# A change to a kernel

A Trainium2 kernel in raw Bass. Each change is traced through the code before it is run; then its result is given, and at the end why.

## The inputs

The reference program's inputs, by name, type and shape:

~~~text
x: float32 [6250, 256]
src: int32 [200000]
dst: int32 [200000]
edge_attr_96: float32 [200000, 96]
L0_gnn_u: float32 [8, 64]
L0_gnn_W1: float32 [608, 1024]
L0_gnn_b1: float32 [1024]
L0_gnn_W2: float32 [1024, 256]
L0_gnn_b2: float32 [256]
L0_mix_W_qkv: float32 [256, 768]
L0_mix_b_qkv: float32 [768]
L0_mix_W_out: float32 [256, 256]
L0_mix_b_out: float32 [256]
L0_ffn_attention_mask: float32 [8, 1, 1, 512]
L0_ffn_wr: float32 [256, 1]
L0_ffn_br: float32 [1]
L0_ffn_w1: float32 [256, 1024]
L0_ffn_b1: float32 [1024]
L0_ffn_w2: float32 [1024, 256]
L0_ffn_b2: float32 [256]
~~~

## The kernel

This version passes the check below. Parts that the changes do not touch are left out, as marked.

~~~python
import numpy as np
import concourse.bass as bass
from concourse import mybir
from concourse.alu_op_type import AluOpType as ALU
from contextlib import ExitStack
ACT = mybir.ActivationFunctionType
f32 = mybir.dt.float32
i32 = mybir.dt.int32
f32r = mybir.dt.float32r
FMAX = float(np.finfo(np.float32).max)
P = 128
NODES, NF = 6250, 256
EDGES, EF = 200000, 96
HID = 1024
GF = 64
TILES = -(-NODES // P)
GT = 4
GROUPS = TILES // GT
LAST = NODES - (TILES - 1) * P
# ... lines 20 to 27 left out
SEL = NODES // 2 - 1
STILES = -(-SEL // P)
SGROUPS = STILES // GT
SLAST = SEL - (STILES - 1) * P
TAIL = 3 * EF - 2 * P
AW = 2 * P + 3 * TAIL
# ... lines 34 to 36 left out
BATCH = 7
EPS = 1e-5
KF = NF // P
DIG = 15
DTOP = 7
ROUNDS = 7
LB = 512
LBLOCKS = -(-STILES * P // LB)
LT = LB // P
KH = HID // P
YROW = NF + 8
TR = 3 * TAIL + 2
# ... lines 49 to 60 left out
def build(nc, x, dstp, edges, u, W1, b1, W2, b2, Wqkv, bqkv, Wout, bout, wr, br, w1, fb1, w2, fb2, out):
    dram = lambda n, s, d=f32: nc.dram_tensor(n, s, d).ap()
    xT_d = dram("xT_d", (GROUPS + 1, P, KF, GT * P))
# ... lines 64 to 66 left out
    base_d = dram("base_d", (NODES, NF))
    att_d = dram("att_d", (NODES, NF))
    yrow_d = dram("yrow_d", (NODES, YROW))
    keep = ExitStack()
    with keep:
        ksb = lambda n, s, d=f32: keep.enter_context(nc.sbuf_tensor(n, s, d))
# ... lines 73 to 79 left out
        idx = ksb("idx", [P, 3, TILES], i32)
        iHead, iTail, iScan = (idx[:, i, :] for i in range(3))
        ic = [ksb(f"ic{i}", [P, 3, GT], i32) for i in range(2)]
# ... lines 83 to 87 left out
        wgt = ksb("wgt", [P, TILES])
# ... lines 89 to 91 left out
        s_out = keep.enter_context(nc.semaphore("d_out"))
# ... lines 93 to 99 left out
        with ExitStack() as ctx:
# ... lines 101 to 172 left out
            wrb = sb("wrb", [P, NF + 1])
            tailT = sb("tailT", [TR, GT * P], f32r)
# ... lines 175 to 307 left out
            s_fs = sem("s_fs")
# ... lines 309 to 313 left out
            s_t2 = sem("s_t2")
# ... lines 315 to 351 left out
            s_A = sem("b_A")
            s_ah = sem("b_ah")
# ... lines 354 to 407 left out
            psA, psH, psO = psT, psQ + psKx, [psR, psC]
            psN, psP, psL, psI = psT[0], psT[1], [psR, psC], psKx[1]
            psY, psG, psF = psT, psQ + psKx, [psR, psC]
# ... lines 411 to 419 left out
            def gather_raw(e, nt, rows, done):
                for t in range(nt):
                    for i, to in enumerate((graw[e][0:rows, t, 0:4, :], graw[e][0:rows, t, 4:8, :])):
                        nc.gpsimd.indirect_dma_start(
# ... lines 424 to 432 stand in the diff
                    engine.wait_ge(s_g0[t], 16)
                elif t == 0:
                    engine.wait_ge(s_g[g % 2], 16 * GT * ((g - 1) // 2) + 16 * chosen(g)[0])
# ... lines 436 to 439 left out
            def gather_scan(e, nt, rows, done):
                for t in range(nt):
                    nc.gpsimd.indirect_dma_start(
                        out=grow[e][0:rows, t, :], out_offset=None, in_=scan_d,
                        in_offset=bass.IndirectOffsetOnAxis(ap=ic[e][0:rows, 2, t:t + 1], axis=0)).then_inc(done, 16)
            bs = dcur[:, 0:GT * NF].bitcast(f32).rearrange("p (t f) -> p t f", t=GT)
# ... lines 446 to 457 stand in the diff
            block = ctx.enter_context(nc.Block())
            @block.sync
            def _(sp):
# ... lines 461 to 491 left out
                for c in range(36, CHUNKS):
# ... lines 493 to 501 left out
                    elif c == 42:
                        for i in range(3):
                            sp.dma_start(rW1t[i * TAIL:(i + 1) * TAIL, :], W1[4 * P:4 * P + TAIL, :]).then_inc(s_wl[5], 16)
                        sp.dma_start(ub[0:GF, :], W1[NF + 3 * EF:NF + 3 * EF + GF, :]).then_inc(s_wl[5], 16)
# ... lines 506 to 533 stand in the diff
                    with sp.Fori(1, 5) as h:
                        for e in range(2):
                            turn(h * 2 + e, e)
# ... lines 537 to 547 left out
            def _(pool):
                nc.gpsimd.memset(ident[:, :], 0.0).then_inc(s_id, 1)
                pool.wait_ge(s_id, 1)
                nc.gpsimd.affine_select(out=ident[:, :], in_=ident[:, :], compare_op=ALU.not_equal, fill=1.0, base=0,
                                        pattern=[[-1, P]], channel_multiplier=1).then_inc(s_const, 1)
# ... lines 553 to 589 left out
                nc.gpsimd.indirect_dma_start(out=fix[:, :], out_offset=None, in_=scan_d,
                                             in_offset=bass.IndirectOffsetOnAxis(ap=fixi[:, 0:1], axis=0)).then_inc(s_fix, 16)
# ... lines 592 to 616 stand in the diff
                    add_attention(0, 0, 32)
# ... lines 618 to 649 stand in the diff
                        gather(g)
                    for g in range(SGROUPS + 1):
                        scatter(g)
                        if g + 2 <= SGROUPS:
                            gather(g + 2)
                    pool.wait_ge(s_out, 16 * STILES)
                last_network()
            @block.vector
            def _(dve):
# ... lines 659 to 876 left out
                def repair():
# ... lines 878 to 880 left out
# ... lines 881 to 889 stand in the diff
                        each = lambda s_: s_[r, cols].rearrange("p (t o) -> p t o", o=1)
                        if part == 0:
                            if isinstance(g, int) and g == 0:
# ... lines 893 to 914 left out
# ... lines 915 to 921 stand in the diff
# ... lines 922 to 925 left out
                            nc.vector.tensor_tensor(agg[r, ts, 2 * EF:3 * EF], asum, each(rcnt).broadcast_to([rows, nt, EF]), ALU.mult).then_inc(s_as, 1)
                            for i in range(2):
                                lo = 3 * EF + i * TAIL
# ... lines 929 to 965 stand in the diff
# ... lines 966 to 971 left out
# ... lines 972 to 978 stand in the diff
# ... lines 979 to 984 left out
# ... lines 985 to 1008 stand in the diff
# ... lines 1009 to 1012 left out
# ... lines 1013 to 1018 stand in the diff
                        aggregates_low(0, t)
                    def turn(g, e, h):
                        nxt = not isinstance(g, int) or g < GROUPS
                        for m in range(KH):
                            relu_low(g, m)
                            if m < 5 and nxt:
# ... lines 1025 to 1041 stand in the diff
                        variances(g)
                    for g in range(2):
                        turn(g, g, 0)
                    with dve.Fori(1, 5) as h:
                        for e in range(2):
# ... lines 1047 to 1056 stand in the diff
                    ins.then_inc(s_cv, 1)
                    dve.wait_ge(s_cv, nc_[0])
                def selection_constants():
                    dve.wait_ge(s_iota, 4)
                    cstep(nc.vector.tensor_copy(num[:, :], numi[:, :]))
                    cstep(nc.vector.tensor_scalar(dtop[:, :], num[:, 0:DTOP], float(1 << 28), None, ALU.mult))
                    for i in range(ROUNDS):
                        cstep(nc.vector.tensor_scalar(digs[:, i, :], num[:, :], float(1 << (24 - 4 * i)), None, ALU.mult))
                    cstep(nc.vector.tensor_scalar(offs[:, :], num[:, 0:LBLOCKS], -float(LB), float(LB), ALU.mult, ALU.add))
                    cstep(nc.vector.tensor_copy(cand[:, 0:DTOP], dtop[:, :]))
                    cstep(nc.vector.tensor_scalar(valid[:, :], node[:, :], float(NODES), None, ALU.is_lt))
                    cstep(nc.vector.tensor_scalar(outside[:, :], valid[:, :], 1.0, None, ALU.subtract))
                    cstep(nc.vector.memset(cnt[:, :], 0.0))
                    cstep(nc.vector.memset(within[:, :, :], 1.0))
                    cstep(nc.vector.memset(within[:, 1, 0:1], 0.0))
                    cstep(nc.vector.memset(rank[:, 0:1], 0.0))
                    cstep(nc.vector.memset(rows_[:, P:P + 1], float(P)))
                    cstep(nc.vector.memset(rows_[0:1, P:P + 1], 0.0))
                    cstep(nc.vector.tensor_copy(tri_b[:, :], tri[:, :]))
                    cstep(nc.vector.tensor_copy(ones_b[:, :], ones[:, :]))
                node_stage()
                def selection():
# ... lines 1079 to 1127 left out
                    cstep(nc.vector.tensor_scalar(cumT[:, :], offs[0:TILES, :], psP[0:TILES, 3 * P:3 * P + 1], None, ALU.add))
# ... lines 1129 to 1138 stand in the diff
                        nc.vector.tensor_scalar(step_[:, b * LB:(b + 1) * LB], rf[0:TILES, :], cumT[:, b:b + 1], None, ALU.is_ge).then_inc(s_step, 1)
                    def ranked(b):
# ... lines 1141 to 1143 left out
                        nc.vector.scalar_tensor_tensor(below[b % 2][:, :], psL[b % 2][:, :], -float(b * LB), rf[:, :], ALU.add, ALU.is_le).then_inc(s_cmp, 1)
# ... lines 1145 to 1159 left out
                def last_network():
                    dve.wait_ge(s_fl, 9)
                    for g in range(SGROUPS + 1):
                        nt, rows = chosen(g)
                        n = slice(0, nt * rows)
                        for m in range(KH):
# ... lines 1166 to 1187 stand in the diff
                            nc.vector.scalar_tensor_tensor(res, psF[k % 2][0:rows, NF:2 * NF], gate, res, ALU.mult, ALU.add).then_inc(s_z, 1)
                            dve.wait_ge(s_z, written(g, t) - 1)
                            nc.vector.scalar_tensor_tensor(zo[0:rows, t, :], psF[k % 2][0:rows, 0:NF], gate, res, ALU.mult, ALU.add).then_inc(s_z, 1)
                            if t + 2 < after:
# ... lines 1192 to 1196 left out
            def _(act):
# ... lines 1198 to 1314 left out
                def turn(g):
                    nt, rows = shape(g)
                    after = shape(g + 1)[0] if g < GROUPS else 0
                    for t in range(GT):
                        if g >= 2:
                            keys(g - 2, t)
                        if t < nt:
                            squares(g, t)
                            base_rows(g, t)
                        if t + 2 < nt:
                            node_columns(g, t + 2)
                        for i in MIDDLE.get((g, t), ()):
                            middle(i)
                        for i in FINE.get((g, t), ()):
                            fine(i)
                    if g + 2 <= GROUPS:
                        nt2, rows2 = shape(g + 2)
                        act.dma_start(xg[g % 2][0:rows2, 0:nt2, :], x_group(g + 2, nt2, rows2)).then_inc(s_xg[g % 2], 16)
                    if g >= 1:
                        act.wait_ge(s_qTo, g * 16)
                    for t in range(GT):
                        if t < after:
                            normalise(g + 1, t)
                        if t < nt:
                            act.wait_ge(s_trq, g * GT + t + 1)
                            nc.scalar.copy(qT[:, :, t * P:t * P + rows],
                                           psT[(nt + t) % 2][:, 0:2 * P].rearrange("p (c n) -> p c n", c=KF)[:, :, 0:rows]).then_inc(s_evq, 1)
                    for t in range(min(after, 2)):
                        node_columns(g + 1, t)
                    act.wait_ge(s_evq, g * GT + nt)
                    act.dma_start(qT_d[bass.ds(g, 1), :, :, 0:nt * rows].rearrange("o p c n -> p (o c) n"), qT[:, :, 0:nt * rows]).then_inc(s_qTo, 16)
# ... lines 1346 to 1428 left out
                for e in range(2):
                    act.dma_start(xTr[e][:, :, :], xT_d[e:e + 1, :, :, :].rearrange("o p c n -> p (o c) n")).then_inc(s_ld[e], 16)
                    for to, src in ((bg[e], base_d), (tg[e], att_d)):
                        act.dma_start(to[:, :, :], src[e * GT * P:(e + 1) * GT * P, :].rearrange("(t p) f -> p t f", p=P)).then_inc(s_lb[e], 16)
                weights(GROUPS)
                def node_stage():
# ... lines 1435 to 1477 stand in the diff
                    nc.scalar.copy(xTs[0][:, :, :], xTr[0][:, :, :]).then_inc(s_xh, 1)
                    high_parts(0, 0, 0)
                    for g in range(2):
                        turn(g, g, 0)
                    with act.Fori(1, 5) as h:
                        for e in range(2):
                            turn(h * 2 + e, e, h)
# ... lines 1485 to 1491 stand in the diff
                    act.wait_ge(s_fw[0], 16)
                    nc.scalar.copy(F1[0][:, :, :], rF1[:, :, :]).then_inc(s_fh, 1)
                    act.wait_ge(s_fw[1], 48)
                    nc.scalar.copy(F2w[:, :, 0, :], rF2[:, :, :]).then_inc(s_fh, 1)
                    act.wait_ge(s_iota, 2)
                    nc.scalar.copy(rf[:, :], ri[:, :]).then_inc(s_fh, 1)
                    for i in range(8):
                        act.wait_ge(s_fp, i + 1)
                        o = psW[i % 4][:, :]
                        nc.scalar.copy(low_piece(i)[1], o if i < 4 else o.rearrange("p (m n) -> p m n", n=NF)).then_inc(s_fl, 1)
                    act.wait_ge(s_fp, 9)
                    nc.scalar.copy(f2b[:, :], psC[:, 0:NF]).then_inc(s_fl, 1)
                    nc.scalar.activation(gf[0][:, 0:1], ones[:, 0:1], ACT.Gelu_apprx_tanh)
                def last_network():
                    def y_high(g):
                        nt, rows = chosen(g)
# ... lines 1508 to 1516 stand in the diff
                        n = nt * rows
                        for m in range(KH):
# ... lines 1519 to 1522 left out
                            nc.scalar.activation(gf[m % 4][:, 0:n], psG[m % 4][:, 0:n], ACT.Gelu_apprx_tanh, bias=f1c[:, m:m + 1]).then_inc(s_ge, 1)
# ... lines 1524 to 1530 stand in the diff
                        if g < SGROUPS:
# ... lines 1532 to 1535 left out
            def _(pe):
# ... lines 1537 to 1613 left out
                def turn(g):
                    nt, rows = shape(g)
                    after = shape(g + 1)[0] if g < GROUPS else 0
                    for t in range(nt):
                        queries_and_keys(g, t)
                        base(g, t)
                        if t + 2 < nt:
                            transpose_nodes(g, t + 2)
                    for step_, t in (("k", 0), ("q", 0), ("q", 1), ("k", 1), ("q", 2), ("q", 3), ("k", 2), ("x", 0), ("x", 1), ("k", 3)):
                        if step_ == "k" and g >= 2:
                            key_products(g - 2, t)
                        elif step_ == "q" and t < nt:
                            transpose_queries(g, t)
                        elif step_ == "x" and t < after:
                            transpose_nodes(g + 1, t)
# ... lines 1629 to 1723 left out
                    tail_part(i)
# ... lines 1725 to 1755 stand in the diff
                    def hidden(g, begun=0):
                        pe.wait_ge(s_xl, g + 1)
                        for m in range(KH):
                            if m >= begun:
# ... lines 1760 to 1769 stand in the diff
                            ins = split_wide(nc, o, [h_[:, m, cols] for h_ in hT], W2w[:, m, :, :], m == 0, m == KH - 1)
# ... lines 1771 to 1779 stand in the diff
                    pe.wait_ge(s_wlo, LOWS + 4)
                    pe.wait_ge(s_xl, 1)
                    for m in range(4):
                        hidden_nodes(0, m)
# ... lines 1784 to 1791 stand in the diff
                def selection():
                    def low_product(i):
                        hi, _, raw = low_piece(i)
# ... lines 1795 to 1825 left out
                def last_network():
                    def transposes(g, tiles):
# ... lines 1828 to 1844 stand in the diff
# ... lines 1845 to 1858 left out
                    for g in range(SGROUPS + 1):
                        nt, rows = chosen(g)
                        for m in range(2 if g == 0 else 0, KH):
                            hidden(g, m)
                        after = chosen(g + 1)[0] if g < SGROUPS else 0
# ... lines 1864 to 1870 stand in the diff
# ... lines 1871 to 1874 left out
                            ins.then_inc(s_f, 1)
# ... lines 1876 to 1901 left out
~~~

## The check

Each version is built for the chip and then run in the instruction-level simulator with its race detector on. The run must end, and the outputs must be finite and agree with the reference within bounds. A version can fail by a data race, a semaphore race, a deadlock, NaN or inf, wrong values, a read of memory that it has not written, or a refusal by the build. The simulator fills memory that was never written with NaN and refuses most reads of bytes that still belong to an earlier tile.

## Change 1, to the kernel above

~~~diff
--- before.py
+++ after.py
@@ -424,9 +424,10 @@
                             out=to.rearrange("p i f -> p (i f)"), out_offset=None, in_=raw_v,
                             in_offset=bass.IndirectOffsetOnAxis(ap=ic[e][0:rows, i, t:t + 1], axis=0)).then_inc(done, 16)
             def gather_chosen(g, t, done):
+                k = place(g) + t
                 nc.gpsimd.indirect_dma_start(
-                    out=yg[g % 2][0:chosen(g)[1], t, :], out_offset=None, in_=yrow_d,
-                    in_offset=bass.IndirectOffsetOnAxis(ap=lst[0:chosen(g)[1], g * GT + t:g * GT + t + 1], axis=0)).then_inc(done, 16)
+                    out=yg[g % 2][0:rows_at(k), t, :], out_offset=None, in_=yrow_d,
+                    in_offset=bass.IndirectOffsetOnAxis(ap=lst[0:rows_at(k), k:k + 1], axis=0)).then_inc(done, 16)
             FIRST = {2: (0,), 3: (1,), 4: (2,), 5: (3,)}
             def wait_chosen(engine, g, t):
                 if g == 0:
@@ -446,12 +447,22 @@
             qT1 = dprv[:, 0:KF * GT * P].bitcast(f32).rearrange("p (c n) -> p c n", c=KF)
             sq = (qT, qT1, xT, kc[:, 0:KF, :])
             stage = (bs, k2[0], xn[0][:, :, 0:NF], xn[1][:, :, 0:NF])
+            def part_of(g):
+                return (2, P) if isinstance(g, int) and g == GROUPS else (3, P) if isinstance(g, int) and g == GROUPS - 1 else (GT, P)
+            def begin(g):
+                return TILES - 2 if isinstance(g, int) and g == GROUPS else g * GT
+            def odd(g, t):
+                return (t + (TILES - 2 if isinstance(g, int) and g == GROUPS else 0)) % 2
             def shape(g):
                 return (1, LAST) if isinstance(g, int) and g == GROUPS else (GT, P)
             def chosen(g):
-                return (1, SLAST) if g == SGROUPS else (GT, P)
+                return (2, P) if g == SGROUPS else (3, P) if g == SGROUPS - 1 else (GT, P)
+            def place(g):
+                return STILES - 2 if g == SGROUPS else g * GT
+            def rows_at(k):
+                return SLAST if k == STILES - 1 else P
             def written(g, t):
-                return g * (3 * GT) + chosen(g)[0] + 2 * (t + 1)
+                return place(g) * 3 + chosen(g)[0] + 2 * (t + 1)
             def x_group(g, nt, rows):
                 return x[bass.ds(g * GT * P, nt * rows), :].rearrange("(t p) f -> p t f", p=rows)
             xs = [xn[0][:, :, 0:NF], xn[1][:, :, 0:NF], q2, k2[0]]
@@ -506,28 +517,36 @@
                         sp.dma_start(ub[GF:GF + 1, :], b1.rearrange("(a b) -> a b", a=1)).then_inc(s_wl[5], 16)
                 def node_stage():
                     def load(g, e):
-                        nt, rows = shape(g)
+                        nt, rows = part_of(g)
                         n = nt * rows
+                        if isinstance(g, int) and g == GROUPS:
+                            for t, (o, lo, n) in enumerate(((GROUPS - 1, (GT - 1) * P, P), (GROUPS, 0, LAST))):
+                                r0 = (begin(g) + t) * P
+                                sp.dma_start(xTr[e][:, :, t * P:t * P + n], xT_d[o:o + 1, :, :, lo:lo + n].rearrange("o p c n -> p (o c) n")).then_inc(s_ld[e], 16)
+                                sp.dma_start(bg[e][0:n, t, :], base_d[r0:r0 + n, :]).then_inc(s_lb[e], 16)
+                                sp.dma_start(tg[e][0:n, t, :], att_d[r0:r0 + n, :]).then_inc(s_lb[e], 16)
+                            return
                         sp.dma_start(xTr[e][:, :, 0:n], xT_d[bass.ds(g, 1), :, :, 0:n].rearrange("o p c n -> p (o c) n")).then_inc(s_ld[e], 16)
                         sp.dma_start(bg[e][0:rows, 0:nt, :],
                                      base_d[bass.ds(g * GT * P, n), :].rearrange("(t p) f -> p t f", p=rows)).then_inc(s_lb[e], 16)
                         sp.dma_start(tg[e][0:rows, 0:nt, :],
                                      att_d[bass.ds(g * GT * P, n), :].rearrange("(t p) f -> p t f", p=rows)).then_inc(s_lb[e], 16)
                     def store(g):
-                        nt, rows = shape(g)
+                        nt, _ = part_of(g)
                         for t in range(nt):
-                            r0 = bass.ds(g * GT * P + t * P, rows)
-                            sp.wait_ge(s_res, g * GT + t + 1)
+                            rows = LAST if isinstance(g, int) and g == GROUPS and t == 1 else P
+                            r0 = bass.ds(begin(g) * P + t * P, rows)
+                            sp.wait_ge(s_res, begin(g) + t + 1)
                             sp.dma_start(out[r0, :], xres[0:rows, t, :]).then_inc(s_st, 16)
-                            sp.wait_ge(s_fin, g * (GT * NFIN) + t * NFIN + NFIN)
+                            sp.wait_ge(s_fin, begin(g) * NFIN + t * NFIN + NFIN)
                             sp.dma_start(yrow_d[r0, :], yr[0:rows, t, :]).then_inc(s_st, 16)
                     def turn(g, e):
-                        nt, rows = shape(g)
+                        nt, rows = part_of(g)
                         if not isinstance(g, int) or g >= 1:
                             store(g - 1)
                         if not isinstance(g, int) or g + 2 <= GROUPS:
                             sp.wait_ge(s_xl, g + 1)
-                            sp.wait_ge(s_x2, g * (2 * GT) + 2 * nt)
+                            sp.wait_ge(s_x2, begin(g) * 2 + 2 * nt)
                             load(g + 2, e)
                     for g in range(2):
                         turn(g, g)
@@ -592,25 +611,33 @@
                 pool.wait_ge(s_fixo, 2)
                 nc.gpsimd.indirect_dma_start(out=scan_d, out_offset=bass.IndirectOffsetOnAxis(ap=fixi[:, 0:1], axis=0),
                                              in_=fix[:, :], in_offset=None).then_inc(s_fixs, 16)
+                pool.wait_ge(s_t2, TILES)
+                pool.wait_ge(s_fs, TILES)
+                nc.gpsimd.iota(numi[:, :], pattern=[[1, DIG]], base=1, channel_multiplier=0).then_inc(s_iota, 1)
+                nc.gpsimd.iota(ri[:, :], pattern=[[1, LB]], base=0, channel_multiplier=0).then_inc(s_iota, 1)
+                nc.gpsimd.memset(tri[:, :], 1.0).then_inc(s_iota, 1)
+                pool.wait_ge(s_iota, 3)
+                nc.gpsimd.affine_select(out=tri[:, :], in_=tri[:, :], compare_op=ALU.is_gt, fill=0.0, base=0,
+                                        pattern=[[1, P]], channel_multiplier=-1).then_inc(s_iota, 1)
                 pool.wait_ge(s_fixs, 16)
                 gather_scan(0, GT, P, s_g0s)
                 early(1, s_ga[1])
                 gather_scan(1, GT, P, s_ga[1])
                 def node_stage():
                     def gather(g, e):
-                        nt, rows = shape(g)
+                        nt, rows = part_of(g)
                         if not isinstance(g, int) or g >= 2:
                             pool.wait_ge(s_am, g * NAM - NAM)
                             pool.wait_ge(s_as, g * NAS - NAS)
                         if not isinstance(g, int) or g >= 3:
                             pool.wait_ge(s_o, g * GT - 2 * GT)
-                        nc.gpsimd.tensor_copy(ic[e][0:rows, :, 0:nt], idx[0:rows, :, bass.ds(g * GT, nt)]).then_inc(s_ic, 1)
+                        nc.gpsimd.tensor_copy(ic[e][0:rows, :, 0:nt], idx[0:rows, :, bass.ds(begin(g), nt)]).then_inc(s_ic, 1)
                         pool.wait_ge(s_ic, g * 2 - 1)
                         pool.sem_inc(s_ic, 1)
                         gather_raw(e, nt, rows, s_ga[e])
                         gather_scan(e, nt, rows, s_ga[e])
                     def add_attention(g, e, n):
-                        nt, rows = shape(g)
+                        nt, rows = part_of(g)
                         pool.wait_ge(s_lb[e], n)
                         nc.gpsimd.tensor_tensor(bg[e][0:rows, 0:nt, :], bg[e][0:rows, 0:nt, :], tg[e][0:rows, 0:nt, :], ALU.add).then_inc(s_bsum, 1)
                     gather(2, 0)
@@ -618,32 +645,31 @@
                     add_attention(1, 1, 32)
                     gather(3, 1)
                     add_attention(2, 0, 64)
-                    with pool.Fori(2, 6) as h:
+                    with pool.Fori(2, 5) as h:
                         gather(h * 2, 0)
                         add_attention(h * 2 - 1, 1, h * 32)
                         gather(h * 2 + 1, 1)
                         add_attention(h * 2, 0, h * 32 + 32)
+                    gather(10, 0)
+                    add_attention(9, 1, 5 * 32)
+                    gather(11, 1)
+                    add_attention(10, 0, 6 * 32)
                     gather(GROUPS, 0)
                     add_attention(GROUPS - 1, 1, 6 * 32)
-                    add_attention(GROUPS, 0, 7 * 32)
+                    add_attention(GROUPS, 0, 6 * 32 + 64)
                 node_stage()
-                nc.gpsimd.iota(numi[:, :], pattern=[[1, DIG]], base=1, channel_multiplier=0).then_inc(s_iota, 1)
-                nc.gpsimd.iota(ri[:, :], pattern=[[1, LB]], base=0, channel_multiplier=0).then_inc(s_iota, 1)
-                nc.gpsimd.memset(tri[:, :], 1.0).then_inc(s_iota, 1)
-                pool.wait_ge(s_iota, 3)
-                nc.gpsimd.affine_select(out=tri[:, :], in_=tri[:, :], compare_op=ALU.is_gt, fill=0.0, base=0,
-                                        pattern=[[1, P]], channel_multiplier=-1).then_inc(s_iota, 1)
                 def last_network():
                     def gather(g):
                         pool.wait_ge(s_lst, g + 1)
                         for t in range(chosen(g)[0]):
                             gather_chosen(g, t, s_g0[t] if g == 0 else s_g[g % 2])
                     def scatter(g):
-                        nt, rows = chosen(g)
-                        for t in range(nt):
+                        for t in range(chosen(g)[0]):
+                            k = place(g) + t
+                            rows = rows_at(k)
                             pool.wait_ge(s_z, written(g, t))
                             nc.gpsimd.indirect_dma_start(
-                                out=out, out_offset=bass.IndirectOffsetOnAxis(ap=lst[0:rows, g * GT + t:g * GT + t + 1], axis=0),
+                                out=out, out_offset=bass.IndirectOffsetOnAxis(ap=lst[0:rows, k:k + 1], axis=0),
                                 in_=zo[0:rows, t, :], in_offset=None).then_inc(s_out, 16)
                     pool.wait_ge(s_st, 32 * TILES)
                     for g in range(2):
@@ -881,9 +907,9 @@
                     nc.vector.tensor_tensor(fix[:, EF:AGG], fix[:, EF:AGG], psR[:, P:P + EF], ALU.add).then_inc(s_fixo, 1)
                 def node_stage():
                     def aggregate(g, e, h, part):
-                        nt, rows = shape(g)
+                        nt, rows = part_of(g)
                         r, ts = slice(0, rows), slice(0, nt)
-                        cols = bass.ds(g * GT, nt)
+                        cols = bass.ds(begin(g), nt)
                         am0, as0 = g * NAM, g * NAS
                         raw = graw[e][r, ts, 1:7, :]
                         msel, ksel = (s_[r, cols, :].rearrange("p t (i o) -> p t i o", o=1).broadcast_to([rows, nt, 6, EF]) for s_ in (mSel, kSel))
@@ -915,7 +941,7 @@
                         else:
                             am, asum = agg[r, ts, EF:2 * EF], agg[r, ts, 0:EF]
                             if not isinstance(g, int) or g >= 1:
-                                dve.wait_ge(s_A, g * GT)
+                                dve.wait_ge(s_A, begin(g))
                             dve.wait_ge(s_am, am0 + 4)
                             nc.vector.tensor_tensor(am, kept[r, ts, 0, :], kept[r, ts, 1, :], ALU.max).then_inc(s_am, 1)
                             dve.wait_ge(s_as, as0 + 4)
@@ -929,37 +955,37 @@
                                 nc.vector.tensor_tensor(agg[r, ts, lo:lo + TAIL], agg[r, ts, EF - TAIL:EF],
                                                         each(rcnt).broadcast_to([rows, nt, TAIL]), ALU.mult).then_inc(s_as, 1)
                     def aggregates_low(g, t):
-                        nt, rows = shape(g)
-                        dve.wait_ge(s_ah, g * (2 * GT) + 2 * t + 2)
+                        nt, rows = part_of(g)
+                        dve.wait_ge(s_ah, begin(g) * 2 + 2 * t + 2)
                         cols, r = slice(t * P, t * P + rows), slice(2 * TAIL, 3 * TAIL)
                         nc.vector.tensor_tensor(aggT[1][:, :, cols],
-                                                psA[t % 2][:, 0:2 * P].rearrange("p (c n) -> p c n", c=2)[:, :, 0:rows],
+                                                psA[odd(g, t)][:, 0:2 * P].rearrange("p (c n) -> p c n", c=2)[:, :, 0:rows],
                                                 aggT[0][:, :, cols].bitcast(f32), ALU.subtract).then_inc(s_al, 1)
-                        nc.vector.tensor_tensor(tailT[r, cols], psA[t % 2][r, 2 * P:2 * P + rows], tailT[r, cols].bitcast(f32),
+                        nc.vector.tensor_tensor(tailT[r, cols], psA[odd(g, t)][r, 2 * P:2 * P + rows], tailT[r, cols].bitcast(f32),
                                                 ALU.subtract).then_inc(s_al, 1)
                     def nodes_low(g, e):
-                        nt, rows = shape(g)
+                        nt, rows = part_of(g)
                         dve.wait_ge(s_xh, g + 1)
                         n = slice(0, nt * rows)
                         nc.vector.tensor_tensor(xTs[1][:, :, n], xTr[e][:, :, n], xTs[0][:, :, n].bitcast(f32), ALU.subtract).then_inc(s_xl, 1)
                     def relu_low(g, m):
-                        nt, rows = shape(g)
+                        nt, rows = part_of(g)
                         n = slice(0, nt * rows)
                         dve.wait_ge(s_rh, g * KH + m + 1)
                         nc.vector.scalar_tensor_tensor(hT[1][:, m, n], psH[m % 4][:, n], 0.0, hT[0][:, m, n].bitcast(f32),
                                                        ALU.max, ALU.subtract).then_inc(s_rl, 1)
                     def add_up(g, e, t):
-                        nt, rows = shape(g)
-                        k = g * GT + t
+                        nt, rows = part_of(g)
+                        k = begin(g) + t
                         dve.wait_ge(s_o, k + 1)
-                        nc.vector.tensor_tensor(x2[0:rows, t, :], bg[e][0:rows, t, :], psO[t % 2][0:rows, NF:2 * NF], ALU.add).then_inc(s_x2, 1)
+                        nc.vector.tensor_tensor(x2[0:rows, t, :], bg[e][0:rows, t, :], psO[odd(g, t)][0:rows, NF:2 * NF], ALU.add).then_inc(s_x2, 1)
                         dve.wait_ge(s_x2, k * 2 + 1)
-                        nc.vector.tensor_tensor(x2[0:rows, t, :], x2[0:rows, t, :], psO[t % 2][0:rows, 0:NF], ALU.add).then_inc(s_x2, 1)
+                        nc.vector.tensor_tensor(x2[0:rows, t, :], x2[0:rows, t, :], psO[odd(g, t)][0:rows, 0:NF], ALU.add).then_inc(s_x2, 1)
                         dve.wait_ge(s_x2, k * 2 + 2)
                         nc.vector.bn_stats(st2[0:rows, t, :], x2[0:rows, t, :]).then_inc(s_ln2, 1)
                     def variances(g):
-                        nt, rows = shape(g)
-                        dve.wait_ge(s_ln2, g * GT + nt)
+                        nt, rows = part_of(g)
+                        dve.wait_ge(s_ln2, begin(g) + nt)
                         r, n = slice(0, rows), slice(0, nt)
                         nc.vector.tensor_tensor(mean2[r, n], st2[r, n, 1], st2[r, n, 4], ALU.add).then_inc(s_va, 1)
                         nc.vector.tensor_tensor(t1[r, n], st2[r, n, 1], st2[r, n, 4], ALU.subtract).then_inc(s_va, 1)
@@ -972,7 +998,7 @@
                         dve.wait_ge(s_va, g * NVA + 6)
                         nc.vector.tensor_scalar(va2[r, n], va2[r, n], EPS, None, ALU.add).then_inc(s_va, 1)
                     def deviation(g):
-                        nt, rows = shape(g)
+                        nt, rows = part_of(g)
                         dve.wait_ge(s_sq2, g + 1)
                         r, n = slice(0, rows), slice(0, nt)
                         nc.vector.reciprocal(t1[r, n], sd2[r, n]).then_inc(s_va, 1)
@@ -985,24 +1011,24 @@
                         dve.wait_ge(s_va, g * NVA + 11)
                         nc.vector.reciprocal(rs2[r, n], t1[r, n]).then_inc(s_va, 1)
                         if not isinstance(g, int) or g >= 1:
-                            dve.wait_ge(s_st, g * (32 * GT))
+                            dve.wait_ge(s_st, begin(g) * 32)
                         nc.vector.tensor_scalar(yr[r, n, NF + 1], t1[r, n], 1.0, None, ALU.add).then_inc(s_va, 1)
                         nc.vector.tensor_copy(yr[r, n, NF + 2], mean2[r, n]).then_inc(s_va, 1)
                         dve.wait_ge(s_va, g * NVA + 12)
                         nc.vector.scalar_tensor_tensor(nm2[r, n], mean2[r, n], -1.0, rs2[r, n], ALU.mult, ALU.mult).then_inc(s_va, 1)
                         nc.vector.tensor_scalar(rs2p[r, n], rs2[r, n], 1.0, None, ALU.add).then_inc(s_va, 1)
                     def finish(g, t):
-                        nt, rows = shape(g)
+                        nt, rows = part_of(g)
                         r = slice(0, rows)
-                        k0 = g * (GT * NFIN) + t * NFIN
-                        dve.wait_ge(s_y, g * GT + t + 1)
+                        k0 = begin(g) * NFIN + t * NFIN
+                        dve.wait_ge(s_y, begin(g) + t + 1)
                         nc.vector.scalar_tensor_tensor(prod[r, :], yr[r, t, 0:NF], 1.0, wrb[r, 0:NF], ALU.mult, ALU.mult,
                                                        accum_out=wst[r, t:t + 1]).then_inc(s_fin, 1)
                         dve.wait_ge(s_fin, k0 + 1)
                         nc.vector.tensor_scalar(yr[r, t, NF:NF + 1], wst[r, t:t + 1], wrb[r, NF:NF + 1],
                                                 None, ALU.add).then_inc(s_fin, 1)
                         if t == nt - 1:
-                            ins = nc.vector.tensor_scalar(wgt[r, bass.ds(g * GT, nt)], wst[r, 0:nt], wrb[r, NF:NF + 1], None, ALU.add)
+                            ins = nc.vector.tensor_scalar(wgt[r, bass.ds(begin(g), nt)], wst[r, 0:nt], wrb[r, NF:NF + 1], None, ALU.add)
                             if isinstance(g, int) and g == GROUPS:
                                 ins.then_inc(s_cv, 1)
                     aggregate(0, 0, 0, 0)
@@ -1013,6 +1039,7 @@
                     dve.wait_ge(s_wlo, LOWS + 4)
                     nc.vector.memset(yr[:, :, NF:YROW], 0.0).then_inc(s_u, 1)
                     dve.wait_ge(s_u, 1)
+                    selection_constants()
                     for part in range(3, 5):
                         aggregate(0, 0, 0, part)
                     for t in range(GT):
@@ -1025,17 +1052,17 @@
                                 aggregate(g + 1, 1 - e, h + e, m)
                             if m == GT - 2 and (not isinstance(g, int) or g >= 1):
                                 deviation(g - 1)
-                            if m >= GT and (not isinstance(g, int) or g >= 1):
+                            if m >= GT and (not isinstance(g, int) or g >= 1) and m - GT < part_of(g - 1)[0]:
                                 finish(g - 1, m - GT)
-                        after = shape(g + 1)[0] if nxt else 0
+                        after = part_of(g + 1)[0] if nxt else 0
                         for t in range(min(after, 2)):
                             aggregates_low(g + 1, t)
                         if nxt:
                             nodes_low(g + 1, 1 - e)
                         dve.wait_ge(s_bsum, g + 1)
                         if not isinstance(g, int) or g >= 1:
-                            dve.wait_ge(s_res, g * GT)
-                        for t in range(shape(g)[0]):
+                            dve.wait_ge(s_res, begin(g))
+                        for t in range(part_of(g)[0]):
                             add_up(g, e, t)
                             if t + 2 < after:
                                 aggregates_low(g + 1, t + 2)
@@ -1047,10 +1074,10 @@
                             turn(h * 2 + e, e, h)
                     for g in range(10, 12):
                         turn(g, g % 2, g // 2)
-                    selection_constants()
                     turn(GROUPS, 0, GROUPS // 2)
                     deviation(GROUPS)
-                    finish(GROUPS, 0)
+                    for t in range(2):
+                        finish(GROUPS, t)
                 nc_ = [0]
                 def cstep(ins):
                     nc_[0] += 1
@@ -1129,10 +1156,10 @@
                     cstep(nc.vector.tensor_copy(rows_[:, 0:P], psP[0:TILES, 2 * P:3 * P]))
                 def y_low(g, t):
                     nt, rows = chosen(g)
-                    dve.wait_ge(s_yh, g * GT + t + 1)
+                    dve.wait_ge(s_yh, place(g) + t + 1)
                     cols = slice(t * P, t * P + rows)
                     nc.vector.tensor_tensor(yT[1][:, :, cols],
-                                            psY[t % 2][:, 0:2 * P].rearrange("p (c n) -> p c n", c=KF)[:, :, 0:rows],
+                                            psY[(place(g) + t) % 2][:, 0:2 * P].rearrange("p (c n) -> p c n", c=KF)[:, :, 0:rows],
                                             yT[0][:, :, cols].bitcast(f32), ALU.subtract).then_inc(s_yl, 1)
                 def rows_of_list():
                     def reached(b):
@@ -1166,22 +1193,22 @@
                             k = g * KH + m
                             dve.wait_ge(s_ge, k + 1)
                             if g:
-                                dve.wait_ge(s_f, g * GT)
+                                dve.wait_ge(s_f, place(g))
                             nc.vector.tensor_copy(gT[0][:, m, n], gf[m % 4][:, n]).then_inc(s_gh, 1)
                             dve.wait_ge(s_gh, k + 1)
                             nc.vector.tensor_tensor(gT[1][:, m, n], gf[m % 4][:, n], gT[0][:, m, n].bitcast(f32), ALU.subtract).then_inc(s_gl, 1)
                             if 4 <= m < 4 + nt:
                                 t = m - 4
-                                dve.wait_ge(s_xr, g * GT + t + 1)
+                                dve.wait_ge(s_xr, place(g) + t + 1)
                                 nc.vector.scalar_tensor_tensor(xsel[0:rows, t, :], f2b[0:rows, :], yg[g % 2][0:rows, t, NF:NF + 1], xsel[0:rows, t, :],
                                                                ALU.mult, ALU.add).then_inc(s_z, 1)
                         after = chosen(g + 1)[0] if g < SGROUPS else 0
                         for t in range(min(after, 2)):
                             y_low(g + 1, t)
                         if g:
-                            dve.wait_ge(s_out, 16 * g * GT)
+                            dve.wait_ge(s_out, 16 * place(g))
                         for t in range(nt):
-                            k = g * GT + t
+                            k = place(g) + t
                             dve.wait_ge(s_f, k + 1)
                             dve.wait_ge(s_z, written(g, t) - 2)
                             gate, res = yg[g % 2][0:rows, t, NF:NF + 1], xsel[0:rows, t, :]
@@ -1435,43 +1462,43 @@
                     nc.scalar.copy(tailT[3 * TAIL:3 * TAIL + 2, :].rearrange("o (t p) -> o t p", p=P),
                                    ones[3 * TAIL:3 * TAIL + 2, :].rearrange("o (t p) -> o t p", t=1).broadcast_to([2, GT, P])).then_inc(s_one, 1)
                     def high_parts(g, e, h):
-                        nt, rows = shape(g)
+                        nt, rows = part_of(g)
                         if not isinstance(g, int) or g >= 1:
                             act.wait_ge(s_h, g * KH)
                         for t in range(nt):
-                            act.wait_ge(s_A, g * GT + t + 1)
+                            act.wait_ge(s_A, begin(g) + t + 1)
                             nc.scalar.copy(aggT[0][:, :, t * P:t * P + rows],
-                                           psA[t % 2][:, 0:2 * P].rearrange("p (c n) -> p c n", c=2)[:, :, 0:rows]).then_inc(s_ah, 1)
-                            nc.scalar.copy(tailT[0:3 * TAIL, t * P:t * P + rows], psA[t % 2][0:3 * TAIL, 2 * P:2 * P + rows]).then_inc(s_ah, 1)
+                                           psA[odd(g, t)][:, 0:2 * P].rearrange("p (c n) -> p c n", c=2)[:, :, 0:rows]).then_inc(s_ah, 1)
+                            nc.scalar.copy(tailT[0:3 * TAIL, t * P:t * P + rows], psA[odd(g, t)][0:3 * TAIL, 2 * P:2 * P + rows]).then_inc(s_ah, 1)
                             if t == min(nt, 2) - 1 and not (isinstance(g, int) and g == 0):
-                                act.wait_ge(s_ld[e], h * 16 + 16)
+                                act.wait_ge(s_ld[e], h * 16 + (32 if isinstance(g, int) and g == GROUPS else 16))
                                 n = slice(0, nt * rows)
                                 nc.scalar.copy(xTs[0][:, :, n], xTr[e][:, :, n]).then_inc(s_xh, 1)
                     def turn(g, e, h):
-                        nt, rows = shape(g)
+                        nt, rows = part_of(g)
                         n = nt * rows
                         for m in range(KH):
                             act.wait_ge(s_h, g * KH + m + 1)
                             if not isinstance(g, int) or g >= 1:
-                                act.wait_ge(s_o, g * GT)
+                                act.wait_ge(s_o, begin(g))
                             nc.scalar.activation(hT[0][:, m, 0:n], psH[m % 4][:, 0:n], ACT.Relu).then_inc(s_rh, 1)
                             if m == 1 and (not isinstance(g, int) or g >= 1):
                                 root(g - 1)
-                            if m >= GT and (not isinstance(g, int) or g >= 1):
+                            if m >= GT and (not isinstance(g, int) or g >= 1) and m - GT < part_of(g - 1)[0]:
                                 norm_rows(g - 1, m - GT)
                         if not isinstance(g, int) or g < GROUPS:
                             high_parts(g + 1, 1 - e, h + e)
                     def root(g):
-                        nt, rows = shape(g)
+                        nt, rows = part_of(g)
                         act.wait_ge(s_va, g * NVA + 7)
                         nc.scalar.sqrt(sd2[0:rows, 0:nt], va2[0:rows, 0:nt]).then_inc(s_sq2, 1)
                     def norm_rows(g, t):
-                        nt, rows = shape(g)
+                        nt, rows = part_of(g)
                         r = slice(0, rows)
                         if t == 0:
                             act.wait_ge(s_va, g * NVA + NVA)
                             if not isinstance(g, int) or g >= 1:
-                                act.wait_ge(s_st, g * (32 * GT))
+                                act.wait_ge(s_st, begin(g) * 32)
                         nc.scalar.activation(yr[r, t, 0:NF], x2[r, t, :], ACT.Identity, bias=nm2[r, t:t + 1], scale=rs2[r, t:t + 1]).then_inc(s_y, 1)
                         nc.scalar.activation(xres[r, t, :], x2[r, t, :], ACT.Identity, bias=nm2[r, t:t + 1], scale=rs2p[r, t:t + 1]).then_inc(s_res, 1)
                     act.wait_ge(s_ld[0], 16)
@@ -1485,7 +1512,8 @@
                     for g in range(10, 13):
                         turn(g, g % 2, g // 2)
                     root(GROUPS)
-                    norm_rows(GROUPS, 0)
+                    for t in range(2):
+                        norm_rows(GROUPS, t)
                 node_stage()
                 def last_weights():
                     act.wait_ge(s_o, TILES)
@@ -1508,9 +1536,9 @@
                         if g:
                             act.wait_ge(s_u1, g * KH)
                         for t in range(nt):
-                            act.wait_ge(s_yt, g * GT + t + 1)
+                            act.wait_ge(s_yt, place(g) + t + 1)
                             nc.scalar.copy(yT[0][:, :, t * P:t * P + rows],
-                                           psY[t % 2][:, 0:2 * P].rearrange("p (c n) -> p c n", c=KF)[:, :, 0:rows]).then_inc(s_yh, 1)
+                                           psY[(place(g) + t) % 2][:, 0:2 * P].rearrange("p (c n) -> p c n", c=KF)[:, :, 0:rows]).then_inc(s_yh, 1)
                     y_high(0)
                     for g in range(SGROUPS + 1):
                         nt, rows = chosen(g)
@@ -1524,7 +1552,7 @@
                             if m < nt:
                                 wait_chosen(act, g, m)
                                 if m == 0 and g:
-                                    act.wait_ge(s_z, written(g - 1, GT - 1))
+                                    act.wait_ge(s_z, written(g - 1, chosen(g - 1)[0] - 1))
                                 y = yg[g % 2]
                                 nc.scalar.activation(xsel[0:rows, m, :], y[0:rows, m, 0:NF], ACT.Identity, bias=y[0:rows, m, NF + 2:NF + 3],
                                                      scale=y[0:rows, m, NF + 1:NF + 2]).then_inc(s_xr, 1)
@@ -1725,31 +1753,31 @@
                 def node_stage():
                     pe.wait_ge(s_one, 1)
                     def transposes(g, tiles):
-                        nt, rows = shape(g)
+                        nt, rows = part_of(g)
                         for t in tiles:
                             if t == 0:
                                 pe.wait_ge(s_am, g * NAM + NAM)
                                 pe.wait_ge(s_as, g * NAS + NAS)
                             if not isinstance(g, int) or g * GT + t >= 2:
-                                pe.wait_ge(s_al, g * (2 * GT) + 2 * t - 2)
+                                pe.wait_ge(s_al, begin(g) * 2 + 2 * t - 2)
                             for i in range(3):
                                 f = min(P, AW - i * P)
-                                ins = nc.tensor.transpose(psA[t % 2][0:f, i * P:i * P + rows], agg[0:rows, t, i * P:i * P + f],
+                                ins = nc.tensor.transpose(psA[odd(g, t)][0:f, i * P:i * P + rows], agg[0:rows, t, i * P:i * P + f],
                                                           ident[0:rows, 0:rows])
                             ins.then_inc(s_A, 1)
                     def hidden_nodes(g, m):
-                        nt, rows = shape(g)
+                        nt, rows = part_of(g)
                         n = slice(0, nt * rows)
                         if not isinstance(g, int) or g * KH + m >= 4:
                             pe.wait_ge(s_rl, g * KH + m - 3)
                         for c in range(KF):
                             split3(nc, psH[m % 4][:, n], [w[:, c, m * P:(m + 1) * P] for w in W1f], [x_[:, c, n] for x_ in xTs], c == 0, False)
                     def hidden_edges(g, m):
-                        nt, rows = shape(g)
+                        nt, rows = part_of(g)
                         n = slice(0, nt * rows)
                         o, w_ = psH[m % 4][:, n], slice(m * P, (m + 1) * P)
                         if m == 0:
-                            pe.wait_ge(s_al, g * (2 * GT) + 2 * nt)
+                            pe.wait_ge(s_al, begin(g) * 2 + 2 * nt)
                         for c in range(2):
                             split3(nc, o, [w[:, 2 + c, w_] for w in W1f], [a[:, c, n] for a in aggT], False, False)
                         nc.tensor.matmul(o, W1t[:, w_], tailT[:, n], start=False, stop=True).then_inc(s_h, 1)
@@ -1760,10 +1788,10 @@
                                 hidden_nodes(g, m)
                             hidden_edges(g, m)
                     def output(g, t):
-                        nt, rows = shape(g)
+                        nt, rows = part_of(g)
                         if not isinstance(g, int) or g * GT + t >= 2:
-                            pe.wait_ge(s_x2, g * (2 * GT) + 2 * t - 2)
-                        o, cols = psO[t % 2][0:rows, :], slice(t * P, t * P + rows)
+                            pe.wait_ge(s_x2, begin(g) * 2 + 2 * t - 2)
+                        o, cols = psO[odd(g, t)][0:rows, :], slice(t * P, t * P + rows)
                         for m in range(KH):
                             if t == 0:
                                 pe.wait_ge(s_rl, g * KH + m + 1)
@@ -1771,9 +1799,9 @@
                         ins.then_inc(s_o, 1)
                     def turn(g, begun=0):
                         hidden(g, begun)
-                        after = shape(g + 1)[0] if not isinstance(g, int) or g < GROUPS else 0
+                        after = part_of(g + 1)[0] if not isinstance(g, int) or g < GROUPS else 0
                         transposes(g + 1, range(min(after, 2)))
-                        for t in range(shape(g)[0]):
+                        for t in range(part_of(g)[0]):
                             output(g, t)
                             if t + 2 < after:
                                 transposes(g + 1, [t + 2])
@@ -1784,8 +1812,9 @@
                     pe.wait_ge(s_fixo, 2)
                     transposes(0, range(GT))
                     turn(0, 4)
-                    with pe.Fori(1, 11) as g:
+                    with pe.Fori(1, 10) as g:
                         turn(g)
+                    turn(10)
                     turn(11)
                     turn(12)
                 node_stage()
@@ -1828,17 +1857,17 @@
                         nt, rows = chosen(g)
                         for t in tiles:
                             wait_chosen(pe, g, t)
-                            if g * GT + t >= 2:
-                                pe.wait_ge(s_yl, g * GT + t - 1)
+                            if place(g) + t >= 2:
+                                pe.wait_ge(s_yl, place(g) + t - 1)
                             for c in range(KF):
-                                ins = nc.tensor.transpose(psY[t % 2][:, c * P:c * P + rows], yg[g % 2][0:rows, t, c * P:(c + 1) * P],
+                                ins = nc.tensor.transpose(psY[(place(g) + t) % 2][:, c * P:c * P + rows], yg[g % 2][0:rows, t, c * P:(c + 1) * P],
                                                           ident[0:rows, 0:rows])
                             ins.then_inc(s_yt, 1)
                     def hidden(g, m):
                         nt, rows = chosen(g)
                         n = slice(0, nt * rows)
                         if m == 0:
-                            pe.wait_ge(s_yl, g * GT + nt)
+                            pe.wait_ge(s_yl, place(g) + nt)
                         if g * KH + m >= 4:
                             pe.wait_ge(s_ge, g * KH + m - 3)
                         if g == 0 and m == 3:
@@ -1864,7 +1893,7 @@
                         if after:
                             transposes(g + 1, range(min(after, 2)))
                         for t in range(nt):
-                            k = g * GT + t
+                            k = place(g) + t
                             if k >= 2:
                                 pe.wait_ge(s_z, written((k - 2) // GT, (k - 2) % GT))
                             o, cols = psF[k % 2][0:rows, :], slice(t * P, t * P + rows)
~~~

### Trace

**Step 1. The hunks in order.**
- `gather_chosen`: `yg`, `lst`; column `k = place(g)+t`, rows `rows_at(k)`.
- Helpers `part_of`, `begin`, `odd`, `place`, `rows_at`; `chosen` and `written` redefined.
- SP: `load` and `store` regrouped, with a special load for group 12; `xTr`, `bg`, `tg`, `s_ld`, `s_lb`, `s_x2`.
- Pool: iotas, `memset` and `affine_select` move ahead of `gather_scan(0,...)`, behind waits on `s_t2` and `s_fs`; node loop shortened to `Fori(2, 5)`; list gather and scatter use `place`.
- DVE node stage: counts via `begin`, banks via `odd`; `selection_constants()` moves to the start; two `finish` calls for group 12.
- DVE last network: `psY` parity, `s_yh`, `s_f`, `s_out`, `s_xr`.
- ACT: same regrouping, `s_ld` target `h * 16 + 32` for group 12.
- PE: same, `Fori(1, 10)` plus `turn(10)`; `psA`, `psO`, `psY` by parity.

**Step 2. Constants.** TILES = 49, LAST = 106, GROUPS = 12. Group 11 becomes tiles 44–46 and group 12 tiles 47–48; 11·4+3+2 = 49. STILES = 25, SLAST = 52, SGROUPS = 6. Group 5 becomes list tiles 20–22 and group 6 tiles 23–24; 5·4+3+2 = 25.

**Step 3. Is group 11 or 12 ever reached with a symbolic index, which would select 4 tiles?**
- PE: the loop runs g = 1..9 and touches g+1 ≤ 10.
- DVE and ACT: `Fori(1, 5)` covers 2..9, touching at most 10.
- Pool: h = 2..4 gathers 4..9; groups 10, 11 and 12 are literal.
- SP: h = 4 gives g = 8, 9 and so `load(10)` and `load(11)` symbolically. Group 11 gets four tiles, rows 5632..6143. They exist, the fourth is unused, and the increments are still 16 and 32.

Nothing consumes a wrong shape.

**Step 4. Load counts.** `s_ld[0]`: groups 0,2,..,10 give 96, and group 12 adds two DMAs, total 128. `high_parts(12, 0, 6)` waits 6·16+32 = 128. `s_lb[0]`: 192 plus four DMAs is 256, and `add_attention(GROUPS, 0, 6 * 32 + 64)` asks 256. On the odd side, group 9 asks 160 and group 11 asks 192, matching five and six loads. Each wait is the full total of everything issued, so the Trainium skill's warning about partial counts of shared DMA semaphores does not bite. The overwrite of `xTr[0]` and `bg[0]` follows `s_xl >= 11` and `s_x2 >= 88`, the end of group 10's use.

**Step 5. PSUM parity.** Tile 46 is `odd(11, 2)` = 0, tile 47 is (0+47)%2 = 1, tile 48 is 0. `transposes` waits `begin(g) * 2 + 2 * t - 2`: tile 47 waits 92 (45 and earlier subtracted), tile 48 waits 94 (46 done). Those are the previous users of those banks. `output` waits the same numbers on `s_x2`. Group 10's t = 0 pass emits `transposes(11, [2])`, and DVE emits `aggregates_low(11, 2)` at the same place. For group 12 `after` is 2, so both are in the head.

**Step 6. Does the last user of `psC` change dangerously?** Formerly tile 47's `add_up` came before group 12's `relu_low` on DVE. Now tile 47 is read from `psO[1]`, which is `psC`, inside group 12, and PE later puts another product there (`psC[:, 0:NF]` is copied after `s_fp` 9). ACT runs `norm_rows(GROUPS, t)` first, waiting `s_va` at 13·NVA, which follows all `add_up(12)`. Only then does it issue `nc.scalar.copy(F1[0]...).then_inc(s_fh, 1)`. PE's wait for that weight is in left-out lines; a product of the copied weights needs it, so the order holds if it is present.

**Step 7. Store, norm and finish.** `finish` makes two `s_fin` increments per tile, matching NFIN per tile under `begin(g) * NFIN`. In turn 12, `m - GT < 3` gives tiles 44–46; the tail does 47–48. `norm_rows(12)` waits `s_st` 47·32 = 1504; SP's `store(11)` supplies it after the three `finish` calls in DVE's turn 12. `dve.wait_ge(s_res, 47)` guards `x2`. The final `32 * TILES` = 1568 is met. `finish(12, 1)` alone bumps `s_cv`, still after the constants.

**Step 8. Agg and hidden buffers.** Group 12 waits `s_A` 47 before `agg` is overwritten, and ACT waits `s_o` 47 before `hT`. Both totals exist after group 11. `high_parts` copies `xTs` at t = 1 for nt = 3 and 2. Operand widths 384 and 256 fit a bank.

**Step 9. Rows 106..127 of tile 48.** `bg`, `tg` and `xTr` at slot t = 1 hold group 10 leftovers in buffer 0, written and finite. They pass only per-row or per-column maths, and `store` writes 106 rows. `wgt` column 48 gains finite values there, and `valid` is built as `node < NODES`. Are `idx`, `mSel`, `kSel`, `rcnt` defined there? Their writers are left out. `ic[e]` now takes all 128 rows of column 48 and these become gather addresses, so this is a residual risk.

**Step 10. Moved constants.** `numi`, `ri` and `tri` are written after `s_t2` and `s_fs` reach TILES; DVE waits `s_iota` 4 before using them. The incrementers and the aliasing of the constant buffers are left out. DVE's `s_iota` wait needs only Pool work that precedes `gather_scan(0, ...)`, and the `s_fixo` count that Pool waits for before it comes from `repair()`, which DVE runs ahead of `selection_constants()`, so these waits form no cycle. `s_cv` counts start at zero as before, and `ones` and `node` are only read.

**Step 11. Gather ring.** `gather(12)` waits `s_am` 11·NAM and `s_o` 40, reached by aggregate(10) and output(9). `gather(11)` posts three tiles. The `s_ga` wait sits in left-out lines that already served a one-tile group.

**Step 12. Last network.** `wait_chosen`: g = 5 asks 128+48 = 176 and g = 6 asks 128+32 = 160, both exact. `written(6, 0)` = 69+2+2 = 73: 69 earlier, two `f2b` steps, two residual steps. PE at k = 23 waits `written(5, 1)` = 67 and k = 24 waits `written(5, 2)` = 69. DVE waits `s_f` 23 and `s_out` 368 before reusing `gT` and `zo`. Transposes of 23 and 24 wait `s_yl` 22 and 23. Rows 52..127 of `yg[0]` slot 1 hold group 4's rows, and scatter writes 52. `gather(6)` follows `scatter(4)`, whose `s_z` wait retires the old `yg` readers.

**Step 13. Weighing.** No printed count, bank or loop bound breaks. The riskiest new access is the 128-row gather and aggregate of tile 48, whose index initialisation is not printed; next is the early constants' memory, which the `s_t2` and `s_fs` waits appear to guard. The nearest PSUM hazard, `psC`, is covered by ACT's `s_va` wait ahead of the `F1[0]` copy. The forecast is a pass, with doubt confined to those unseen lines.

Verdict before the run: it passes the check (chance of passing: 69 in 100).

### Result

The version passed the check.

## Why change 1 passed

A near version failed with a data race:

~~~text
PsumBankConflict: PSUM bank conflict (core 0): Activation READ(psT1) and the earlier PE WRITE(psT1) both use PSUM bank 1, partitions 0-31, and nothing orders them: the earlier instruction is PE instruction #2958 and engine Activation is only synchronized with PE instructions through #2955.
Prior Instruction I-10203 :  PE Matmult out=[dt.float32@psT1_set+256:[[512, 96], [1, 128]]] in=[dt.float32@ident_set:[[128, 128], [1, 128]], dt.float32@agg_177_set+256:[[1408, 128], [1, 96]]] start_tensor_calc=True stop_tensor_calc=True is_transpose=True tile_size=(128, 128) tile_position=(0, 0)  update:S[b_A]++1
[cut]
~~~

From that version to this one:

~~~diff
--- before.py
+++ after.py
@@ -1813,6 +1813,7 @@
                     transposes(0, range(GT))
                     turn(0, 4)
-                    with pe.Fori(1, 11) as g:
+                    with pe.Fori(1, 10) as g:
                         turn(g)
+                    turn(10)
                     turn(11)
                     turn(12)
~~~

The tightest place is the PE loop bound. `part_of` returns three tiles for group 11 only when `g` is a Python int, so a loop index sees four. With `pe.Fori(1, 11)`, the trip g = 10 computes `after = part_of(g + 1)[0]` as 4, and its `t = 1` output emits `transposes(g + 1, [t + 2])` for a tile that group 11 no longer has. `s_A` then reaches 48 instead of 47.

For group 12 tile 0, ACT's `act.wait_ge(s_A, begin(g) + t + 1)` asks for 48, and the surplus increment satisfies it before tile 47 is transposed.

The message fits. The write is a transpose to `psT1` from `agg` at offset 256, that is slot 0, and only group 12 puts slot 0 in bank 1 through `odd`. ACT is synchronised through #2955, three instructions before #2958. That is likely the last product of `hidden(11)`, which ACT awaits through `s_h`.

In the passing version `pe.Fori(1, 10)` and the literal `turn(10)` give `after` = 3.

The trace in hindsight. The forecast was right. Step 3 decided it: "the loop runs g = 1..9 and touches g+1 ≤ 10" closes the very place where the near version fails, though the step does not follow what a fourth tile would do to `s_A`. Step 13 ranks other places as riskiest and does not name this bound.

Step 7 rests on NFIN, whose value is left out. Steps 6, 9, 10 and 11 say that they lean on unprinted lines: the `s_fh` wait, the index writers, the incrementers of `s_t2` and `s_fs`, and the `s_ga` wait. The pass settles those doubts for the simulator; nothing was run on a chip.

To carry over. When a helper returns a short shape only for literal group numbers, check for every engine's loop whether the index, index + 1 or any other group that its body passes on (SP's `load(g + 2, e)` here) reaches a special group. One surplus semaphore increment can release a later reader of the same PSUM bank.
